# A change to a kernel

A Trainium2 kernel in raw Bass for eight cores. Each change is traced through the code before it is run; then its result is given, and at the end why.

## The inputs

From the reference program:

~~~python
kernel_name = 'mk_adaln_d1_jaxref_1024_270b5f'
~~~

The reference program's inputs, by name, type and shape, before any split over the cores:

~~~text
L0_attn_hidden_states: float32 [8, 2048, 1024]
L0_attn_Wq: float32 [1024, 1024]
L0_attn_Wk: float32 [1024, 1024]
L0_attn_Wv: float32 [1024, 1024]
L0_attn_conv_q: float32 [1024, 4]
L0_attn_conv_k: float32 [1024, 4]
L0_attn_conv_v: float32 [1024, 4]
L0_attn_Wb: float32 [1024, 4]
L0_attn_fir_short: float32 [4, 256, 3]
L0_attn_fir_long: float32 [4, 256, 31]
L0_attn_Wg: float32 [1024, 4]
L0_attn_bg: float32 [4]
L0_attn_Wl: float32 [1024, 12]
L0_attn_bl: float32 [12]
L0_attn_log_temp: float32 [4]
L0_attn_rms_w: float32 [256]
L0_attn_Wo: float32 [1024, 1024]
L0_ffn_weight: float32 [1024, 1024]
L0_ffn_aux_weight1: float32 [1024, 1024]
L0_ffn_aux_weight2: float32 [1024, 1024]
L0_ffn_bias: float32 [1024]
L0_c: float32 [8, 1024]
L0_wmod: float32 [1024, 6144]
~~~

## The kernel

This version passes the check below. Parts that the changes do not touch are left out, as marked.

~~~python
import numpy as np
import ml_dtypes
from collections import namedtuple
from contextlib import ExitStack
import concourse.bass as bass
import concourse.mybir as mybir
from concourse.bass_utils import run_bass_kernel_spmd
F32 = mybir.dt.float32
BF16 = mybir.dt.bfloat16
AF = mybir.ActivationFunctionType
ALU = mybir.AluOpType
AXL = mybir.AxisListType
BF = ml_dtypes.bfloat16
L = 2048
D = 1024
H = 4
NC = 16
NBLK = 8
NOF = 4
KINDS = ("k", "q", "v")
CB = dict(eye=0, md=128, ui=256, fa=384, fb=512, f64=640, ia=768, ic=896, one=1024, ones3=1028,
          ml=1156, mb=1284, ist=1412)
CB_W = 1444
CF = dict(mhalf=0, ebase=8, one=14)
CF_W = 16
# ... lines 26 to 93 left out
def _prep_core_inputs(ins, bidx, consts):
# ... lines 95 to 117 left out
    m["small"] = np.concatenate(
        [np.tile(b20, (128, 2)), np.tile(g("L0_attn_log_temp"), (128, 1)),
         col8(np.tile(g("L0_attn_rms_w"), 4))], axis=1)
# ... lines 121 to 124 left out
Need = namedtuple("Need", "key")
Step = namedtuple("Step", "opts after ring nbanks first sem land")
class Queue:
    def __init__(self, name, sem):
        self.name = name
        self.sem = sem
        self.count = 0
        self.at = 0.0
        self.passed = {}
class Slots:
    def __init__(self, bufs):
        self.free = [(0.0, i, b, None) for i, b in enumerate(bufs)]
        self.n = len(bufs)
    def give(self, buf, tok):
        self.n += 1
        self.free.append((tok.at, self.n, buf, tok))
        self.free.sort(key=lambda s: s[:2])
    def ready(self, n):
        return self.free[n - 1][0] if len(self.free) >= n else None
    def take(self, n):
        got, self.free = self.free[:n], self.free[n:]
        return got
class Share:
    def __init__(self, pool, cap):
        self.pool = pool
        self.cap = cap
    def give(self, buf, tok):
        self.cap += 1
        self.pool.give(buf, tok)
    def ready(self, n):
        return self.pool.ready(n) if n <= self.cap else None
    def take(self, n):
        self.cap -= n
        return self.pool.take(n)
class Program:
    HOP = 120.0
    PIPE = 160.0
    SLACK = 150.0
    def __init__(self, queues, target, e):
        self.q = queues
        self.target = target
        self.e = e
        self.board = {}
        self.dma_at = 0.0
        self.values = {}
    def post(self, *key_tok):
        assert key_tok[:-1] not in self.board, key_tok[:-1]
        self.board[key_tok[:-1]] = key_tok[-1]
    def start_of(self, step, name):
        q = self.q[name]
        t = q.at
        for tok in step.after:
            t = max(t, tok.at + self.HOP)
        if step.ring is not None:
            t = max(t, step.ring.ready(step.nbanks) + self.HOP)
        return t
# ... lines 181 to 183 left out
        after = list(step.after)
        banks = None
# ... lines 186 to 264 left out
def mmw(n):
    return max(56.0, 4.0 + 0.43 * n)
def build_nc():
    nc = bass.Bass("TRN2", target_bir_lowering=False)
    din = {}
    def dram(name, shape, dt=F32, kind="ExternalInput"):
        din[name] = nc.dram_tensor(name, shape, dt, kind=kind).ap()
        return din[name]
# ... lines 273 to 293 left out
    with stack:
        def sb(name, cols, dt=BF16, parts=128, on=stack):
            return on.enter_context(nc.sbuf_tensor(name, [parts, cols], dt))
        def sem(name):
            return stack.enter_context(nc.semaphore(name))
        eng_sem = {n: sem("s_" + n) for n in ("tensor", "vector", "scalar", "gpsimd", "sync")}
        def st(eng, after, emits, work, first=0.0, ring=None, nbanks=1):
            return Step({eng: (emits, work)}, [t for t in after if t is not None], ring, nbanks, first, None, 0.0)
        def either(after, vec, vwork, act, awork, first=0.0):
            return Step({"vector": (vec, vwork), "scalar": (act, awork)},
                        [t for t in after if t is not None], None, 1, first, None, 0.0)
        def dma(eng, sm, after, emits, nbytes, first=0.0):
            return Step({eng: (emits, 60.0 if eng == "sync" else 600.0)}, [t for t in after if t is not None],
                        None, 1, first, sm, nbytes / 330.0)
        def evac(after, out, src, n, first=0.0):
            return either(after, [lambda e: e.tensor_copy(out, src)], 160 + 1.04 * n,
                          [lambda e: e.copy(out, src)], 155 + 0.84 * n, first)
# ... lines 311 to 320 left out
        modc = sb("modc", 32, F32)
# ... lines 322 to 331 left out
        kst = [sb("kst%d" % i, 2048) for i in range(2)]
        C = lambda name, n=128: cb[:, CB[name]:CB[name] + n]
        eye = C("eye")
        one11 = cf[0:1, CF["one"]:CF["one"] + 1]
        pro = ExitStack()
        with pro:
            P_ = lambda name, cols, dt=BF16, parts=128: sb(name, cols, dt, parts, pro)
# ... lines 339 to 357 left out
        E = sb("E", 1024)
        NN = sb("NN", 1024)
        Tst = [sb("Tst%d" % i, 512) for i in range(2)]
        gt = [sb("gt%d" % i, 192, F32) for i in range(2)]
        S = sb("S", 2048)
        ktm = sb("ktm", 1024)
        att = sb("att", 512)
        Xb = sb("X", 1024)
# ... lines 366 to 372 left out
        with pa:
            A = lambda name, cols, dt=BF16, parts=128: sb(name, cols, dt, parts, pa)
            wv_sb = A("wv_sb", 8192)
            cdiag = A("cdiag", 96 * 128)
            xs = [A("xs%d" % i, 1024, F32) for i in range(2)]
            xn = [A("xn%d" % i, 1024) for i in range(2)]
            lnst = [A("lnst%d" % i, 34, F32) for i in range(2)]
            hb = [A("h%d" % i, 2048) for i in range(2)]
            zb = {k: A("z_" + k, 8 * 260) for k in KINDS}
        pc_ = ExitStack()
        with pc_:
            B = lambda name, cols, dt=BF16, parts=128: sb(name, cols, dt, parts, pc_)
            gb_rep = B("gb_rep", 1024, F32)
            xf = [B("xf%d" % i, 1024, F32) for i in range(4)]
            ofm = [B("ofm%d" % i, 1024) for i in range(NOF)]
            xn2 = [B("xn2_%d" % i, 1024) for i in range(2)]
            h2 = [B("h2_%d" % i, 1024) for i in range(2)]
            th = [B("th%d" % i, 1024, F32) for i in range(2)]
            bst = [B("bst%d" % i, 40, F32) for i in range(2)]
            brow3 = B("brow3", 1024, BF16, 3)
        dn = [stack.enter_context(nc.psum_tensor("ps%d" % i, [128, 512], F32)) for i in range(8)]
        block = stack.enter_context(nc.Block())
        s_c = sem("s_consts")
        s_fl = sem("s_fir")
        s_pool = {n: sem("s_" + n) for n in ("wbgl", "w2a", "w2b", "w1a", "w1b", "w3a", "w3b", "sa", "ca",
                                             "wk0", "wk1", "wq0", "wq1", "wv0", "wv1", "wo")}
        s_x = [sem("s_x%d" % i) for i in range(2)]
        s_o = sem("s_o")
        s_rd = sem("s_rd")
        s_bf = sem("s_bf")
        s_rep = sem("s_rep")
        s_w = sem("s_w123")
        s_mst = sem("s_mst")
        s_of = [sem("s_of%d" % i) for i in range(NOF)]
        s_xf = [sem("s_xf%d" % i) for i in range(4)]
        s_out = [sem("s_out%d" % i) for i in range(4)]
        s_row = [sem("s_row%d" % i) for i in range(2)]
        s_wl = sem("s_wl")
        def bview(bank):
            return bank.bitcast(BF16)
        def weave(target, handle):
            queues = {n: Queue(n, s) for n, s in eng_sem.items()}
            prog = Program(queues, target, handle)
            post = prog.post
            banks = Slots([d[:, :] for d in dn])
            ring = Share(banks, 8)
            ring_v = Share(banks, 2)
            ring_x = Share(banks, 2)
            ring_l = Share(banks, 1)
            ring_i = Share(banks, 3)
            ring_p = Share(banks, 2)
# ... lines 424 to 430 left out
            def loads():
                tok = yield dma("sync", s_c, [], [
                    lambda e: e.dma_start(cb[:], din["cb"][:, :]),
                    lambda e: e.dma_start(cf[:], din["cf"][:, :]),
                    lambda e: e.dma_start(small[:], din["small"][:, :]),
                    lambda e: e.dma_start(convw[:], din["convw"][:, :]),
                    lambda e: e.dma_start(ccol[:], din["ccol"][:, :]),
                ], 5e5, 1e6)
                post("consts", tok)
                flight = [None, None]
                def load(n, out, src, nb, after=()):
                    t = yield dma("gpsimd", s_pool[n], list(after) + [flight[0]],
                                  [lambda e: e.dma_start(out, src)], nb, 1e5)
                    flight[:] = [flight[1], t]
                    return t
# ... lines 446 to 515 left out
            def row_of(v, half, src, tok, after_row):
                c = yield Need(("cfm",))
                mm = yield st("tensor", [tok, c], lambda b: [
                    (lambda e, g=g: e.matmul(b[0:1, :], cfm[:, g:g + 1], src(g), start=(g == 0), stop=(g == 7)))
                    for g in range(8)], 8 * mmw(512), ring=ring)
                post("row_mm", v, half, mm)
                row = rowb[:, 0:512]
                ev = yield evac([mm] + after_row, row, mm.banks[0][0:1, :], 512)
                ring.give(mm.banks[0], ev)
                return row, ev
            def col_of(v, half, row, ev, plus):
                mm = yield st("tensor", [ev], lambda b: [
                    (lambda e, i=i: e.matmul(b[:, i:i + 1], row[0:1, 128 * i:128 * (i + 1)], one11, start=True, stop=True))
                    for i in range(4)], 500, ring=ring)
                o = 8 * v + 4 * half
                e2 = yield st("vector", [mm], [lambda e, b=mm.banks[0]: e.tensor_scalar(
                    modc[:, o:o + 4], b[:, 0:4], plus, None, ALU.add)], 160)
                ring.give(mm.banks[0], e2)
                return mm, e2
            def mod_front():
                free = []
                for v, name in ((0, "sa"), (1, "ca")):
                    tok = yield Need((name,))
                    src = (wq_sb, wv_sb)[v]
                    for half in range(2):
                        row, ev = yield from row_of(v, half, lambda g: src[:, 1024 * g + 512 * half:1024 * g + 512 * half + 512],
                                                    tok, free)
                        mm, e2 = yield from col_of(v, half, row, ev, float(v))
                        free = [mm]
                        post("mod", v, half, e2)
                post("rowfree", mm)
# ... lines 547 to 591 left out
            def w123():
                last = []
                ws = {("w2", 0): ("w2a",), ("w2", 1): ("w2b",), ("w1", 0): ("w1a",), ("w1", 1): ("w1b",)}
                for half, e0 in ((0, 0), (1, 0), (0, 4), (1, 4)):
                    a = yield Need(ws[("w2", e0 // 4)])
                    b_ = yield Need(ws[("w1", half)])
                    for eb_ in range(e0, e0 + 4):
                        mm = yield st("tensor", [a, b_], lambda b, eb_=eb_, half=half: [
                            (lambda e, g=g: e.matmul(
                                b[:, :], w2_sb[:, 1024 * g + 128 * eb_:1024 * g + 128 * (eb_ + 1)],
                                w1t_sb[:, 1024 * g + 512 * half:1024 * g + 512 * half + 512],
                                start=(g == 0), stop=(g == 7))) for g in range(8)], 8 * mmw(512), -600, ring=ring)
                        ev = yield evac([mm], w12t[:, 1024 * eb_ + 512 * half:1024 * eb_ + 512 * half + 512], mm.banks[0], 512)
                        ring.give(mm.banks[0], ev)
                        last.append(ev)
                outs = []
                for half in range(2):
                    t3 = yield Need(("w3a",) if half == 0 else ("w3b",))
                    for cblk in range(8):
                        mm = yield st("tensor", [t3] + last, lambda b, cblk=cblk, half=half: [
                            (lambda e, g=g: e.matmul(
                                b[:, :], w12t[:, 1024 * g + 128 * cblk:1024 * g + 128 * (cblk + 1)],
                                w3_sb[:, 1024 * g + 512 * half:1024 * g + 512 * half + 512],
                                start=(g == 0), stop=(g == 7))) for g in range(8)], 8 * mmw(512), -600, ring=ring)
                        ev = yield evac([mm], w2_sb[:, 1024 * cblk + 512 * half:1024 * cblk + 512 * half + 512], mm.banks[0], 512)
                        ring.give(mm.banks[0], ev)
                        outs.append(ev)
                t = yield dma("sync", s_w, outs, [lambda e: e.dma_start(w123_d[:, :], w2_sb[:])], 2e6)
                post("w123_mm", mm)
                post("w123_done", t)
            def ln():
                for b in range(NBLK):
                    app = []
                    for i in range(2):
                        n = 2 * b + i
                        fr = prog.board.get(("x_used", n - 2))
                        ld = yield dma("sync", s_x[i], [fr], [lambda e, n=n, i=i: e.dma_start(xs[i][:], x_r[n, :, :])], 5e5)
                        app.append(ld)
                    s = lnst[b % 2]
                    toks = []
                    for i in range(2):
                        t = yield st("vector", [app[i]] + ([prog.board[("ln_app", b - 2)]] if b >= 2 else []), [
                            (lambda e, i=i, hf=hf: e.bn_stats(s[:, 12 * i + 6 * hf:12 * i + 6 * hf + 6],
                                                              xs[i][:, 512 * hf:512 * (hf + 1)])) for hf in range(2)], 1350)
                        toks.append(t)
                    t = yield st("vector", toks, [
                        (lambda e, i=i: e.bn_aggr(s[:, 24 + 2 * i:26 + 2 * i], s[:, 12 * i:12 * i + 12])) for i in range(2)], 340)
                    t = yield st("vector", [t], [lambda e: e.tensor_scalar(
                        s[:, 28:30], s[:, 25:29:2], 1e-5, None, ALU.add)], 160)
                    t = yield st("gpsimd", [t], [lambda e: e.tensor_tensor(
                        s[:, 30:32], s[:, 28:30], cf[:, 0:2], ALU.pow)], 600)
                    tn = yield st("vector", [t], [lambda e: e.scalar_tensor_tensor(
                        s[:, 32:34], s[:, 24:28:2], -1.0, s[:, 30:32], ALU.mult, ALU.mult)], 160)
                    trd = [prog.board.get(("xn_used", b - 1))]
                    if b >= 1:
                        trd = [(yield Need(("xn_used", b - 1)))]
                    ap = []
                    for i in range(2):
                        u = yield either([t, tn] + trd, [lambda e, i=i: e.tensor_scalar(
                            xn[i][:], xs[i][:], s[:, 24 + 2 * i:25 + 2 * i], s[:, 30 + i:31 + i], ALU.subtract, ALU.mult)], 830,
                            [lambda e, i=i: e.activation(xn[i][:], xs[i][:], AF.Identity, bias=s[:, 32 + i:33 + i],
                                                         scale=s[:, 30 + i:31 + i])], 1240)
                        post("x_used", 2 * b + i, u)
                        ap.append(u)
                    post("ln_app", b, ap[1])
                    mods = []
                    for v in range(2):
                        for half in range(2):
                            mods.append((yield Need(("mod", v, half))))
                    hfree = []
                    if b >= 2:
                        for k in KINDS:
                            hfree.append((yield Need(("proj_mm", k, b - 2))))
                        hfree.append((yield Need(("bgl_mm", b - 2))))
                    hv = hb[b % 2]
                    evs = []
                    for q4 in range(2):
                        mm = yield st("tensor", ap, lambda bk, q4=q4: [
                            (lambda e, g=g, i=i: e.transpose(
                                bview(bk)[:, 256 * (g % 4) + 128 * i:256 * (g % 4) + 128 * (i + 1)],
                                xn[i][:, 128 * g:128 * (g + 1)], eye))
                            for g in range(4 * q4, 4 * q4 + 4) for i in range(2)], 8 * mmw(128), 500, ring=ring)
                        bk = mm.banks[0]
                        sl = [(g, hv[:, 256 * g:256 * (g + 1)], bview(bk)[:, 256 * (g % 4):256 * (g % 4 + 1)],
                               modc[:, 8 + g:9 + g], modc[:, g:g + 1]) for g in range(4 * q4, 4 * q4 + 4)]
                        ev = yield either(
                            [mm] + mods + hfree,
                            [(lambda e, o=o, s_=s_, a=a, c=c: e.tensor_scalar(o, s_, a, c, ALU.mult, ALU.add))
                             for _, o, s_, a, c in sl], 4 * 405,
                            [(lambda e, o=o, s_=s_, a=a, c=c: e.activation(o, s_, AF.Identity, bias=c, scale=a))
                             for _, o, s_, a, c in sl], 4 * 550, 300)
                        ring.give(bk, ev)
                        evs.append(ev)
                    post("xn_used", b, mm)
                    post("h", b, evs)
            wsb = {"k": wk_sb, "q": wq_sb, "v": wv_sb}
            def proj():
                for b in range(NBLK):
                    hv = hb[b % 2]
                    h_ok = yield Need(("h", b))
                    for k in KINDS:
                        wt = wsb[k]
                        zv = zb[k][:].rearrange("p (m t) -> p m t", m=8)
                        for p in range(4):
                            w_ok = yield Need(("w" + k, p // 2))
                            zfree = []
                            if b > 0:
                                zfree = [(yield Need(("conv_mm", k, b - 1))), (yield Need(("z_head", k, b)))]
                            bk = None
                            for i in range(2):
                                for g4 in (0, 4):
                                    part = lambda bk: [
                                        (lambda e, g=g: e.matmul(
                                            bk[:, 256 * i:256 * (i + 1)],
                                            wt[:, 2048 * p + 256 * g + 128 * i:2048 * p + 256 * g + 128 * (i + 1)],
                                            hv[:, 256 * g:256 * (g + 1)], start=(g == 0), stop=(g == 7)))
                                        for g in range(g4, g4 + 4)]
                                    if bk is None:
                                        mm = yield st("tensor", h_ok + [w_ok], part, 4 * mmw(256), -300, ring=ring_p)
                                        bk = mm.banks[0]
                                    else:
                                        mm = yield st("tensor", h_ok + [w_ok], part(bk), 4 * mmw(256), -300)
                            ev = yield evac([mm] + zfree, zv[:, 2 * p:2 * p + 2, 4:260],
                                            bk.rearrange("p (m t) -> p m t", m=2), 512, 200)
                            ring_p.give(bk, ev)
                            post("z", k, b, p, ev)
                        post("proj_mm", k, b, mm)
            def conv():
                for b in range(NBLK):
                    for ki, k in enumerate(KINDS):
                        zv = zb[k][:].rearrange("p (m t) -> p m t", m=8)
# ... lines 723 to 878 left out
                def spread(j, src, after):
                    t = yield st("vector", after, [lambda e: e.tensor_tensor(
                        E[:, 512 * j:512 * (j + 1)].rearrange("p (h b t) -> p h b t", h=4, b=4),
                        src.unsqueeze(2).broadcast_to([128, 4, 4, 32]), mb, ALU.mult)], 425, 800)
                    return t
# ... lines 884 to 1038 left out
            def spectra():
                flt = yield Need(("filters",))
                for n in range(NC):
# ... lines 1042 to 1044 left out
                    for nm, mat, fw, dst, src in (("a", "fa", 0, y1, vt), ("b", "fb", 1, y2, vt), ("c", "f64", 2, yc, eb)):
                        fwt = (fwa, fwb, fwc)[fw]
                        sofs = vts if nm != "c" else [(yield Need(("e_ok", n)))]
                        for half in range(2):
                            fwk = yield Need(("fw", fw, half))
                            mm = yield st("tensor", sofs, lambda bk, half=half, src=src, mat=mat: [lambda e: e.matmul(
                                bk[:, :], C(mat), src[:, 512 * half:512 * (half + 1)], start=True, stop=True)],
                                mmw(512), ring=ring_x)
                            post("xf_mm", n, nm, half, (mm, [fwk] + yfree, dst, fwt))
# ... lines 1054 to 1056 left out
            def products():
                for n in range(NC):
                    ys = {}
                    for nm in "abc":
                        for half in range(2):
                            mm, after, dst, fwt = yield Need(("xf_mm", n, nm, half))
                            bk = mm.banks[0]
                            t = yield st("vector", [mm] + after, [lambda e: e.tensor_tensor(
                                dst[:, 512 * half:512 * (half + 1)], bk, fwt[:, 512 * half:512 * (half + 1)], ALU.mult)], 690)
                            ring_x.give(bk, t)
                            ys[nm, half] = t
                    post("ys", n, ys)
            def longs():
                for n in range(NC):
# ... lines 1071 to 1074 left out
                    for half in range(2):
# ... lines 1076 to 1082 left out
                        t = yield st("vector", [mm] + sm, [
                            (lambda e, h=h, bk=bk: e.scalar_tensor_tensor(
                                mos[n % 2][:, 256 * h:256 * (h + 1)], bk[:, 256 * (h % 2):256 * (h % 2 + 1)],
                                ex[:, c, h, 2:3], m01[h][:], ALU.mult, ALU.add)) for h in (2 * half, 2 * half + 1)], 960)
                        ring_l.give(bk, t)
                        post("mfin", n, 2 * half, t)
                        post("mfin", n, 2 * half + 1, t)
                        mfs.append(t)
                    post("l_mm", n, mm)
                    post("vmix", n, mfs[-1])
                    post("m", n, mfs)
            def bfront():
                for n in range(NC):
                    b, c = divmod(n, 2)
                    kv = lambda m: kst[b % 2][:, 1024 * c + 128 * m:1024 * c + 128 * (m + 1)]
                    qv = lambda m: qst[b % 2][:, 1024 * c + 128 * m:1024 * c + 128 * (m + 1)]
                    fk = yield Need(("fm", "k", b))
                    mm = yield st("tensor", [fk], lambda tb: [
                        (lambda e, m=m: e.transpose(bview(tb)[:, 128 * m:128 * (m + 1)], kv(m), eye))
                        for m in range(8)], 8 * mmw(128), -100, ring=ring)
                    post("kt_mm", n, mm)
                    tb = mm.banks[0]
                    fr = [(yield Need(("su_mm", n - 1)))] if n >= 1 else [(yield Need(("w123_done",)))]
                    t = yield either([mm] + fr, [lambda e: e.tensor_copy(ktm[:], bview(tb))], 691,
                                     [lambda e: e.copy(ktm[:], bview(tb))], 1000)
                    ring.give(tb, t)
                    post("ktm", n, t)
                    fq = yield Need(("fm", "q", b))
                    mm = yield st("tensor", [fk, fq], lambda bk: [
                        (lambda e, h=h, d=d: e.matmul(bk[:, 128 * h:128 * (h + 1)], kv(2 * h + d), qv(2 * h + d),
                                                      start=(d == 0), stop=(d == 1)))
                        for h in range(4) for d in range(2)], 8 * mmw(128), -100, ring=ring)
                    post("att_mm", n, mm)
                    bk = mm.banks[0]
                    fr = [(yield Need(("o_mm", n - 1)))] if n >= 1 else []
                    t = yield st("vector", [mm] + fr, [lambda e: e.tensor_tensor(
                        att[:].rearrange("p (h t) -> p h t", h=4), bk.rearrange("p (h t) -> p h t", h=4),
                        C("ui").unsqueeze(1).broadcast_to([128, 4, 128]), ALU.mult)], 690)
                    ring.give(bk, t)
                    post("att", n, t)
            def recur():
                s_ok = []
                su = None
                for n in range(NC):
                    b, c = divmod(n, 2)
                    kv = lambda m: kst[b % 2][:, 1024 * c + 128 * m:1024 * c + 128 * (m + 1)]
                    qv = lambda m: qst[b % 2][:, 1024 * c + 128 * m:1024 * c + 128 * (m + 1)]
                    fk = yield Need(("fm", "k", b))
                    vb = yield Need(("vb_ok", n))
                    T_ok = yield Need(("T", n))
                    xts = []
                    if n > 0:
                        for p in range(2):
                            mm = yield st("tensor", [fk] + s_ok, lambda bk, p=p: [
                                (lambda e, h=h, d=d: e.matmul(
                                    bk[:, 256 * (h % 2):256 * (h % 2 + 1)], kv(2 * h + d),
                                    S[:, 512 * h + 256 * d:512 * h + 256 * (d + 1)], start=(d == 0), stop=(d == 1)))
                                for h in (2 * p, 2 * p + 1) for d in range(2)], 4 * mmw(256), 1500, ring=ring_r)
                            bk = mm.banks[0]
                            t = yield st("vector", [mm, vb, ymm], [
                                (lambda e, h=h, bk=bk: e.scalar_tensor_tensor(
                                    Xb[:, 256 * h:256 * (h + 1)], bk[:, 256 * (h % 2):256 * (h % 2 + 1)],
                                    nbt[:, 4 * n + h:4 * n + h + 1], vbs[n % 2][:, 256 * h:256 * (h + 1)],
                                    ALU.mult, ALU.add)) for h in (2 * p, 2 * p + 1)], 960, 1500)
                            ring_r.give(bk, t)
                            xts.append(t)
                        post("ks_mm", n, mm)
                        post("x_tok", n, xts[1])
                        X = Xb
                        fq = yield Need(("fm", "q", b))
                        qs = yield st("tensor", [fq] + s_ok, lambda b0, b1: [
                            (lambda e, h=h, d=d, bk=(b0, b1)[h // 2]: e.matmul(
                                bk[:, 256 * (h % 2):256 * (h % 2 + 1)], qv(2 * h + d),
                                S[:, 512 * h + 256 * d:512 * h + 256 * (d + 1)], start=(h % 2 == 0 and d == 0),
                                stop=False, skip_group_check=True))
                            for h in range(4) for d in range(2)], 8 * mmw(256), 1000, ring=ring_q, nbanks=2)
                        post("qs_mm", n, qs)
                    else:
                        xts = [vb, vb]
                        X = vbs[0]
# ... lines 1163 to 1228 left out
            def norm_of_outputs():
                obn = ob[:].bitcast(BF16)
                last = []
                for n in range(NC):
# ... lines 1233 to 1237 left out
                    t = yield st("vector", [t], [lambda e: e.tensor_scalar(
                        ost[:, 4:8], ost[:, 0:4], 256e-5, None, ALU.add)], 160, 300)
                    t = yield st("gpsimd", [t], [lambda e: e.tensor_tensor(ost[:, 8:12], ost[:, 4:8], cf[:, 0:4], ALU.pow)],
                                 1015, 600)
                    t = yield st("scalar", [t], [lambda e: e.mul(obn[:, 0:256], ob[:, 0:256], ost[:, 8:9])], 506, 100)
                    for hs in ((1,), (2, 3)):
                        t = yield either([t], [(lambda e, h=h: e.tensor_scalar(
                            obn[:, 256 * h:256 * (h + 1)], ob[:, 256 * h:256 * (h + 1)], ost[:, 8 + h:9 + h], None, ALU.mult))
                            for h in hs], 500 * len(hs),
                            [(lambda e, h=h: e.mul(obn[:, 256 * h:256 * (h + 1)], ob[:, 256 * h:256 * (h + 1)],
                                                   ost[:, 8 + h:9 + h])) for h in hs], 506 * len(hs), 100)
                    last = [t]
                    t = yield dma("sync", s_o, [t], [lambda e: e.dma_start(o_d[n, :, :], obn[:, 0:1024])], 2.5e5)
                    post("o_sp", n, t)
            def next_weights():
                rest = []
                for v in (2, 4, 3, 5):
                    for i in range(4):
                        rest.append((yield Need(("mrest", v, i))))
                rp = yield dma("sync", s_rep, rest, [
                    lambda e: e.dma_start(ga_rep, row_d[0:1, :].broadcast_to([128, 1024]))], 5e5)
                post("ga", rp)
                kd = yield Need(("proj_mm", "k", NBLK - 1))
                wo_ok = yield dma("gpsimd", s_pool["wo"], [kd], [lambda e: e.dma_start(wk_sb[:], din["wo"][:, :])], 4e6)
                for g in range(8):
                    t = yield st("vector", [wo_ok, rp], [lambda e: e.scalar_tensor_tensor(
                        wk_sb[:, 1024 * g:1024 * (g + 1)], wk_sb[:, 1024 * g:1024 * (g + 1)], rmsw16[:, g:g + 1],
                        ga_rep, ALU.mult, ALU.mult)], 1220)
                post("wo_f", t)
            def next_product():
                qd = yield Need(("proj_mm", "q", NBLK - 1))
                wd = yield Need(("w123_done",))
                w_ok = yield dma("sync", s_wl, [qd, wd], [lambda e: e.dma_start(wq_sb[:], w123_d[:, :])], 2e6)
                rest = []
                for v in (2, 4, 3, 5):
                    for i in range(4):
                        rest.append((yield Need(("mrest", v, i))))
                xu = [(yield Need(("x_used", 2 * NBLK - 2))), (yield Need(("x_used", 2 * NBLK - 1)))]
                late = []
                for key in [("conv_mm", "k", NBLK - 1), ("xn_used", NBLK - 1), ("proj_mm", "v", NBLK - 2), ("bgl_mm", NBLK - 2)]:
                    late.append((yield Need(key)))
                biasf = zb["k"][0:1, 0:2048].bitcast(F32)
                brow, brow2 = xs[0][0:1, :], xs[1][0:1, :]
                bh = [hb[0][0:1, 0:1024], hb[0][0:1, 1024:2048], xn[0][0:1, :]]
                bl = yield dma("sync", s_bf, late, [lambda e: e.dma_start(biasf, din["biasf"][:, :])], 4e3)
                toks = []
                for half in range(2):
                    mm = yield st("tensor", [w_ok] + rest, lambda bk, half=half: [
                        (lambda e, g=g: e.matmul(bk[0:1, :], sbc[:, g:g + 1],
                                                 wq_sb[:, 1024 * g + 512 * half:1024 * g + 512 * half + 512],
                                                 start=(g == 0), stop=(g == 7))) for g in range(8)],
                        8 * mmw(512), ring=ring)
                    t = yield st("vector", [mm, bl] + xu + late, [lambda e, half=half, b=mm.banks[0]: e.tensor_tensor(
                        brow[:, 512 * half:512 * (half + 1)], biasf[:, 512 * half:512 * (half + 1)], b[0:1, :], ALU.add)], 690)
                    ring.give(mm.banks[0], t)
                    toks.append(t)
                sbmm = mm
                src = brow
                for i in range(3):
                    t = yield st("scalar", toks, [lambda e, i=i, src=src: e.copy(bh[i], src)], 1000)
                    if i < 2:
                        dst = (brow2, brow)[i]
                        t = yield st("vector", [t], [lambda e, i=i, src=src, dst=dst: e.tensor_tensor(
                            dst, src, bh[i], ALU.subtract)], 1200)
                        src = dst
                    toks = [t]
                for g in range(8):
                    t = yield st("vector", [sbmm, w_ok] + rest, [lambda e: e.tensor_scalar(
                        wq_sb[:, 1024 * g:1024 * (g + 1)], wq_sb[:, 1024 * g:1024 * (g + 1)],
                        modc[:, 24 + g:25 + g], None, ALU.mult)], 430)
                post("w123_f", t)
                over = []
                for key in [("proj_mm", "v", NBLK - 1), ("bgl_mm", NBLK - 1), ("xn_used", NBLK - 1)] + [
                        ("conv_mm", k, NBLK - 1) for k in KINDS]:
                    over.append((yield Need(key)))
                t = yield dma("sync", s_rd, toks + over, [
                    (lambda e, i=i: e.dma_start(brow3[i:i + 1, :], bh[i])) for i in range(3)], 6e3)
                over.append(t)
                post("over", over)
                rp = yield dma("sync", s_rep, over + [(yield Need(("ga",)))], [
                    lambda e: e.dma_start(gb_rep[:], row_d[1:2, :].broadcast_to([128, 1024]))], 5e5)
                post("rep", rp)
            def cloads():
                over = yield Need(("over",))
                for n in range(NC):
                    i, j = n % NOF, n % 4
                    sp = yield Need(("o_sp", n))
                    after = over if n < NOF else [(yield Need(("wo_mm", n - NOF)))]
                    t = yield dma("sync", s_of[i], after + [sp], [lambda e: e.dma_start(
                        ofm[i][:].rearrange("p (m t) -> p m t", m=8), o_d[n, :, :], transpose=True)], 5e5)
                    post("ofm", n, t)
                    after = over if n < 4 else [(yield Need(("out", n - 4)))]
                    t = yield dma("sync", s_xf[j], after, [lambda e: e.dma_start(xf[j][:], x_r[n, :, :])], 5e5)
                    post("xf", n, t)
            def output():
# ... lines 1333 to 1344 left out
            def ln2a():
                for n in range(NC):
                    x = xf[n % 4]
                    bs = bst[n % 2]
                    fr = [(yield Need(("xn2", n - 2)))] if n >= 2 else []
                    xts, sts = [], []
                    for half in range(2):
                        mm, xt = yield Need(("wo_half", n, half))
                        t2 = yield st("vector", [mm, xt], [lambda e, half=half, b=mm.banks[0]: e.tensor_tensor(
                            x[:, 512 * half:512 * (half + 1)], x[:, 512 * half:512 * (half + 1)], b, ALU.add)], 690)
                        ring.give(mm.banks[0], t2)
                        xts.append(t2)
                        t = yield st("vector", [t2] + fr, [lambda e, half=half: e.bn_stats(
                            bs[:, 12 + 6 * half:18 + 6 * half], x[:, 512 * half:512 * (half + 1)])], 680)
                        sts.append(t)
                    post("x2", n, xts)
                    t = yield st("vector", sts, [lambda e: e.bn_aggr(bs[:, 24:26], bs[:, 12:24])], 170)
                    t = yield st("vector", [t], [lambda e: e.tensor_scalar(bs[:, 26:27], bs[:, 25:26], 1e-5, None, ALU.add)], 160)
                    post("lnvar", n, t)
            def ln2b():
                over = yield Need(("over",))
                for n in range(NC):
                    x = xf[n % 4]
                    bs = bst[n % 2]
                    t = yield Need(("lnvar", n))
                    t = yield st("gpsimd", [t], [lambda e: e.tensor_tensor(bs[:, 27:28], bs[:, 26:27], cf[:, 0:1], ALU.pow)], 500, 2000)
                    fr = [(yield Need(("h2t", n - 2)))] if n >= 2 else over
                    tn = yield st("vector", [t], [lambda e: e.scalar_tensor_tensor(
                        bs[:, 28:29], bs[:, 24:25], -1.0, bs[:, 27:28], ALU.mult, ALU.mult)], 160)
                    t = yield either([t, tn] + fr, [lambda e: e.tensor_scalar(
                        xn2[n % 2][:], x[:], bs[:, 24:25], bs[:, 27:28], ALU.subtract, ALU.mult)], 830,
                        [lambda e: e.activation(xn2[n % 2][:], x[:], AF.Identity, bias=bs[:, 28:29],
                                                scale=bs[:, 27:28])], 1240)
                    post("xn2", n, t)
                    mm = yield st("tensor", [t], lambda tb: [
                        (lambda e, m=m: e.transpose(bview(tb)[:, 128 * m:128 * (m + 1)],
                                                    xn2[n % 2][:, 128 * m:128 * (m + 1)], eye))
                        for m in range(8)], 8 * mmw(128), 300, ring=ring)
                    post("h2t", n, mm)
                    tb = mm.banks[0]
                    fr = [(yield Need(("f_mm", n - 2)))] if n >= 2 else over
                    t = yield either([mm] + fr, [lambda e: e.tensor_copy(h2[n % 2][:], bview(tb))], 691,
                                     [lambda e: e.copy(h2[n % 2][:], bview(tb))], 1000)
                    ring.give(tb, t)
                    post("h2", n, t)
            def ffn():
                wf = [(yield Need(("w123_f",)))] + (yield Need(("over",)))
                for n in range(NC):
                    t = yield Need(("h2", n))
                    for half in range(2):
                        mm = yield st("tensor", [t] + wf, lambda bk, half=half: [
                            (lambda e, g=g: e.matmul(
                                bk[:, :], h2[n % 2][:, 128 * g:128 * (g + 1)],
                                wq_sb[:, 1024 * g + 512 * half:1024 * g + 512 * half + 512], start=(g == 0), stop=False))
                            for g in range(8)] + [lambda e: e.matmul(
                                bk[:, :], cb[0:3, CB["ones3"]:CB["ones3"] + 128], brow3[:, 512 * half:512 * (half + 1)],
                                start=False, stop=True)], 9 * mmw(512), ring=ring)
                        post("f_half", n, half, mm)
                    post("f_mm", n, mm)
            def final():
                rp = yield Need(("rep",))
                over = yield Need(("over",))
                for n in range(NC):
                    x = xf[n % 4]
                    xts = yield Need(("x2", n))
                    ths = []
                    thf = [(yield Need(("fin", n - 2)))] if n >= 2 else over
                    for half in range(2):
                        mm = yield Need(("f_half", n, half))
# ... lines 1414 to 1418 left out
            def residual():
                rp = yield Need(("rep",))
                for n in range(NC):
                    x = xf[n % 4]
                    xts = yield Need(("x2", n))
                    ths = yield Need(("th", n))
                    t3 = yield st("vector", ths + [rp], [lambda e: e.tensor_tensor(
                        th[n % 2][:], th[n % 2][:], gb_rep[:], ALU.mult)], 1150)
                    t4 = yield st("vector", [t3] + xts, [lambda e: e.tensor_tensor(x[:], x[:], th[n % 2][:], ALU.add)], 1150)
                    post("fin", n, t4)
                    t = yield dma("sync", s_out[n % 4], [t4], [lambda e, n=n: e.dma_start(out_r[n, :, :], x[:])], 5e5)
                    post("out", n, t)
            prog.run([loads(), setup(), filters(), mod_front(), w123(), ln(), recur(), outs_of_recurrence(), norm_of_outputs(), inverse(),
                      gates(), bfront(), vtokens(), mixing(), vscaled(),
                      spectra(), products(), longs(), conv(), proj(), mod_rest(), next_weights(), next_product(), cloads(),
                      output(), ln2a(), ln2b(), ffn(), final(), residual()])
            outs = [prog.board[("out", n)] for n in range(NC - 4, NC)]
            if target == "sync":
                for t in outs:
                    handle.wait_ge(t.sem, t.value)
        @block.tensor
        def _(e):
            weave("tensor", e)
        @block.vector
        def _(e):
            weave("vector", e)
        @block.scalar
        def _(e):
            weave("scalar", e)
        @block.gpsimd
        def _(e):
            weave("gpsimd", e)
        @block.sync
        def _(e):
            weave("sync", e)
    return nc
def kernel(**inputs):
    consts = _build_consts()
    nc = build_nc()
    in_maps = [_prep_core_inputs(inputs, b, consts) for b in range(8)]
    res = run_bass_kernel_spmd(nc, in_maps, core_ids=list(range(8)))
    return np.stack([r["out"] for r in res.results], axis=0).reshape(8, L, D)
~~~

## The check

Each version is built for the chip and then run in the instruction-level simulator with its race detector on. The run must end, and the outputs must be finite and agree with the reference within bounds. A version can fail by a data race, a semaphore race, a deadlock, NaN or inf, wrong values, a read of memory that it has not written, or a refusal by the build. The simulator fills memory that was never written with NaN and refuses most reads of bytes that still belong to an earlier tile.

## Change 1, to the kernel above

~~~diff
--- before.py
+++ after.py
@@ -385,8 +385,8 @@
             gb_rep = B("gb_rep", 1024, F32)
             xf = [B("xf%d" % i, 1024, F32) for i in range(4)]
             ofm = [B("ofm%d" % i, 1024) for i in range(NOF)]
-            xn2 = [B("xn2_%d" % i, 1024) for i in range(2)]
-            h2 = [B("h2_%d" % i, 1024) for i in range(2)]
+            xn2 = [B("xn2_%d" % i, 1024) for i in range(3)]
+            h2 = [B("h2_%d" % i, 1024) for i in range(3)]
             th = [B("th%d" % i, 1024, F32) for i in range(2)]
             bst = [B("bst%d" % i, 40, F32) for i in range(2)]
             brow3 = B("brow3", 1024, BF16, 3)
@@ -408,6 +408,9 @@
         s_out = [sem("s_out%d" % i) for i in range(4)]
         s_row = [sem("s_row%d" % i) for i in range(2)]
         s_wl = sem("s_wl")
+        s_kt = sem("s_kt")
+        s_h = [sem("s_h%d" % i) for i in range(4)]
+        s_h2 = [sem("s_h2%d" % i) for i in range(3)]
         def bview(bank):
             return bank.bitcast(BF16)
         def weave(target, handle):
@@ -642,9 +645,9 @@
                         s[:, 30:32], s[:, 28:30], cf[:, 0:2], ALU.pow)], 600)
                     tn = yield st("vector", [t], [lambda e: e.scalar_tensor_tensor(
                         s[:, 32:34], s[:, 24:28:2], -1.0, s[:, 30:32], ALU.mult, ALU.mult)], 160)
-                    trd = [prog.board.get(("xn_used", b - 1))]
+                    trd = []
                     if b >= 1:
-                        trd = [(yield Need(("xn_used", b - 1)))]
+                        trd = yield Need(("xn_used", b - 1))
                     ap = []
                     for i in range(2):
                         u = yield either([t, tn] + trd, [lambda e, i=i: e.tensor_scalar(
@@ -664,25 +667,20 @@
                             hfree.append((yield Need(("proj_mm", k, b - 2))))
                         hfree.append((yield Need(("bgl_mm", b - 2))))
                     hv = hb[b % 2]
+                    turned = []
+                    for i in range(2):
+                        u = yield dma("sync", s_h[2 * (b % 2) + i], [ap[i]] + hfree, [lambda e, i=i: e.dma_start(
+                            hv.rearrange("p (g t) -> p g t", g=8)[:, :, 128 * i:128 * (i + 1)], xn[i][:], transpose=True)], 2.5e5)
+                        turned.append(u)
+                    post("xn_used", b, turned)
                     evs = []
                     for q4 in range(2):
-                        mm = yield st("tensor", ap, lambda bk, q4=q4: [
-                            (lambda e, g=g, i=i: e.transpose(
-                                bview(bk)[:, 256 * (g % 4) + 128 * i:256 * (g % 4) + 128 * (i + 1)],
-                                xn[i][:, 128 * g:128 * (g + 1)], eye))
-                            for g in range(4 * q4, 4 * q4 + 4) for i in range(2)], 8 * mmw(128), 500, ring=ring)
-                        bk = mm.banks[0]
-                        sl = [(g, hv[:, 256 * g:256 * (g + 1)], bview(bk)[:, 256 * (g % 4):256 * (g % 4 + 1)],
-                               modc[:, 8 + g:9 + g], modc[:, g:g + 1]) for g in range(4 * q4, 4 * q4 + 4)]
-                        ev = yield either(
-                            [mm] + mods + hfree,
-                            [(lambda e, o=o, s_=s_, a=a, c=c: e.tensor_scalar(o, s_, a, c, ALU.mult, ALU.add))
-                             for _, o, s_, a, c in sl], 4 * 405,
-                            [(lambda e, o=o, s_=s_, a=a, c=c: e.activation(o, s_, AF.Identity, bias=c, scale=a))
-                             for _, o, s_, a, c in sl], 4 * 550, 300)
-                        ring.give(bk, ev)
+                        sl = [(g, hv[:, 256 * g:256 * (g + 1)], modc[:, 8 + g:9 + g], modc[:, g:g + 1])
+                              for g in range(4 * q4, 4 * q4 + 4)]
+                        ev = yield st("vector", turned + mods, [
+                            (lambda e, o=o, a=a, c=c: e.tensor_scalar(o, o, a, c, ALU.mult, ALU.add))
+                            for _, o, a, c in sl], 4 * 200, 300)
                         evs.append(ev)
-                    post("xn_used", b, mm)
                     post("h", b, evs)
             wsb = {"k": wk_sb, "q": wq_sb, "v": wv_sb}
             def proj():
@@ -1097,15 +1095,11 @@
                     kv = lambda m: kst[b % 2][:, 1024 * c + 128 * m:1024 * c + 128 * (m + 1)]
                     qv = lambda m: qst[b % 2][:, 1024 * c + 128 * m:1024 * c + 128 * (m + 1)]
                     fk = yield Need(("fm", "k", b))
-                    mm = yield st("tensor", [fk], lambda tb: [
-                        (lambda e, m=m: e.transpose(bview(tb)[:, 128 * m:128 * (m + 1)], kv(m), eye))
-                        for m in range(8)], 8 * mmw(128), -100, ring=ring)
-                    post("kt_mm", n, mm)
-                    tb = mm.banks[0]
                     fr = [(yield Need(("su_mm", n - 1)))] if n >= 1 else [(yield Need(("w123_done",)))]
-                    t = yield either([mm] + fr, [lambda e: e.tensor_copy(ktm[:], bview(tb))], 691,
-                                     [lambda e: e.copy(ktm[:], bview(tb))], 1000)
-                    ring.give(tb, t)
+                    t = yield dma("sync", s_kt, [fk] + fr, [lambda e: e.dma_start(
+                        ktm[:].rearrange("p (m t) -> p m t", m=8), kst[b % 2][:, 1024 * c:1024 * (c + 1)],
+                        transpose=True)], 2.5e5)
+                    post("kt_mm", n, t)
                     post("ktm", n, t)
                     fq = yield Need(("fm", "q", b))
                     mm = yield st("tensor", [fk, fq], lambda bk: [
@@ -1274,8 +1268,9 @@
                         rest.append((yield Need(("mrest", v, i))))
                 xu = [(yield Need(("x_used", 2 * NBLK - 2))), (yield Need(("x_used", 2 * NBLK - 1)))]
                 late = []
-                for key in [("conv_mm", "k", NBLK - 1), ("xn_used", NBLK - 1), ("proj_mm", "v", NBLK - 2), ("bgl_mm", NBLK - 2)]:
+                for key in [("conv_mm", "k", NBLK - 1), ("proj_mm", "v", NBLK - 2), ("bgl_mm", NBLK - 2)]:
                     late.append((yield Need(key)))
+                late += yield Need(("xn_used", NBLK - 1))
                 biasf = zb["k"][0:1, 0:2048].bitcast(F32)
                 brow, brow2 = xs[0][0:1, :], xs[1][0:1, :]
                 bh = [hb[0][0:1, 0:1024], hb[0][0:1, 1024:2048], xn[0][0:1, :]]
@@ -1307,9 +1302,10 @@
                         modc[:, 24 + g:25 + g], None, ALU.mult)], 430)
                 post("w123_f", t)
                 over = []
-                for key in [("proj_mm", "v", NBLK - 1), ("bgl_mm", NBLK - 1), ("xn_used", NBLK - 1)] + [
+                for key in [("proj_mm", "v", NBLK - 1), ("bgl_mm", NBLK - 1)] + [
                         ("conv_mm", k, NBLK - 1) for k in KINDS]:
                     over.append((yield Need(key)))
+                over += yield Need(("xn_used", NBLK - 1))
                 t = yield dma("sync", s_rd, toks + over, [
                     (lambda e, i=i: e.dma_start(brow3[i:i + 1, :], bh[i])) for i in range(3)], 6e3)
                 over.append(t)
@@ -1368,24 +1364,18 @@
                     bs = bst[n % 2]
                     t = yield Need(("lnvar", n))
                     t = yield st("gpsimd", [t], [lambda e: e.tensor_tensor(bs[:, 27:28], bs[:, 26:27], cf[:, 0:1], ALU.pow)], 500, 2000)
-                    fr = [(yield Need(("h2t", n - 2)))] if n >= 2 else over
+                    fr = [(yield Need(("h2t", n - 3)))] if n >= 3 else over
                     tn = yield st("vector", [t], [lambda e: e.scalar_tensor_tensor(
                         bs[:, 28:29], bs[:, 24:25], -1.0, bs[:, 27:28], ALU.mult, ALU.mult)], 160)
                     t = yield either([t, tn] + fr, [lambda e: e.tensor_scalar(
-                        xn2[n % 2][:], x[:], bs[:, 24:25], bs[:, 27:28], ALU.subtract, ALU.mult)], 830,
-                        [lambda e: e.activation(xn2[n % 2][:], x[:], AF.Identity, bias=bs[:, 28:29],
+                        xn2[n % 3][:], x[:], bs[:, 24:25], bs[:, 27:28], ALU.subtract, ALU.mult)], 830,
+                        [lambda e: e.activation(xn2[n % 3][:], x[:], AF.Identity, bias=bs[:, 28:29],
                                                 scale=bs[:, 27:28])], 1240)
                     post("xn2", n, t)
-                    mm = yield st("tensor", [t], lambda tb: [
-                        (lambda e, m=m: e.transpose(bview(tb)[:, 128 * m:128 * (m + 1)],
-                                                    xn2[n % 2][:, 128 * m:128 * (m + 1)], eye))
-                        for m in range(8)], 8 * mmw(128), 300, ring=ring)
-                    post("h2t", n, mm)
-                    tb = mm.banks[0]
-                    fr = [(yield Need(("f_mm", n - 2)))] if n >= 2 else over
-                    t = yield either([mm] + fr, [lambda e: e.tensor_copy(h2[n % 2][:], bview(tb))], 691,
-                                     [lambda e: e.copy(h2[n % 2][:], bview(tb))], 1000)
-                    ring.give(tb, t)
+                    fr = [(yield Need(("f_mm", n - 3)))] if n >= 3 else over
+                    t = yield dma("sync", s_h2[n % 3], [t] + fr, [lambda e: e.dma_start(
+                        h2[n % 3][:].rearrange("p (m t) -> p m t", m=8), xn2[n % 3][:], transpose=True)], 2.5e5)
+                    post("h2t", n, t)
                     post("h2", n, t)
             def ffn():
                 wf = [(yield Need(("w123_f",)))] + (yield Need(("over",)))
@@ -1394,7 +1384,7 @@
                     for half in range(2):
                         mm = yield st("tensor", [t] + wf, lambda bk, half=half: [
                             (lambda e, g=g: e.matmul(
-                                bk[:, :], h2[n % 2][:, 128 * g:128 * (g + 1)],
+                                bk[:, :], h2[n % 3][:, 128 * g:128 * (g + 1)],
                                 wq_sb[:, 1024 * g + 512 * half:1024 * g + 512 * half + 512], start=(g == 0), stop=False))
                             for g in range(8)] + [lambda e: e.matmul(
                                 bk[:, :], cb[0:3, CB["ones3"]:CB["ones3"] + 128], brow3[:, 512 * half:512 * (half + 1)],
~~~

### Trace

1. The diff in order.
- `xn2` and `h2` go from two buffers to three, each [128, 1024] BF16, inside `pc_`.
- New semaphores are `s_kt`, `s_h[0..3]` and `s_h2[0..2]`.
- `ln`: `xn_used` becomes a list of tokens. Two DMA transposes per block write `hb[b % 2]` directly, and the scale and shift then run in place on the vector engine.
- `bfront`: `ktm` is filled by a DMA transpose from `kst`, with no bank and no evacuation.
- `next_product`: `late` and `over` take the `xn_used` list.
- `ln2b` and `ffn`: index `n % 3`, with `h2` filled by a DMA transpose.

2. `ln` transposes, b = 0. `hfree` is empty, and `xn[i]` is written by the step whose token is `ap[i]`. The DMA waits on it and writes columns 128i to 128i+127 of each 256-column group of `hb[0]`. The two DMAs write disjoint columns. The in-place `tensor_scalar` waits on `turned`, both tokens, plus `mods`. At b = 1, `trd` is the list from b = 0, so neither `xn` buffer is rewritten before its read ends. At b = 2, `hfree` holds `proj_mm` of k, q and v and `bgl_mm` for b = 0, so `hb[0]` is free. The last trip, b = 7, follows the same lines with b = 5. `hb` is closed by `[ap[i]] + hfree`.

3. Can two in-flight DMAs share one of the new semaphores? `s_h[0]` is used at b = 0, 2, 4 and 6. The b = 2 issue waits on `proj_mm` of b = 0, which waited on `h` of b = 0, which waited on the full count. `s_kt` at n waits on `su_mm` of n - 1; the code producing that token is left out, and it is the reader of `ktm`, as the old buffer guard required. `s_h2[n % 3]` at n = 3 waits on `f_mm` 0, after `h2` 0. Each count is consumed before the next increment is issued.

4. Operand rules. The Trainium skill's DMA page wants an HWDGE issuer, an SBUF destination, a 2-byte dtype and 32-byte alignment. All three sites use `"sync"` and BF16, and offsets are multiples of 256 bytes. Every printed transpose goes out on SP, `cloads` included, so only one transposing stream exists and the two-stream corruption does not arise. `hv.rearrange` is called on the handle rather than on `hv[:]`; the printed lines do not decide whether the handle carries that method, though the language's own example calls `tensor.rearrange`.

5. `bfront`. `fr` for n = 0 is `w123_done`, kept; for n = 8 it is `su_mm` 7. `kst` is read by the DMA after `fk`, and `kt_mm` now names the DMA token, so any reuse guard on it waits for the read to end. `su_mm` n - 1 does not depend on `kt_mm` n in the printed lines, so no cycle shows.

6. `ln2b` and `ffn`, n = 0, 1, 2: `over` guards both buffers. At n = 3 `h2t` 0 frees `xn2[0]` and `f_mm` 0 frees `h2[0]`; n = 15 uses slot 0 after n = 12. The `ffn` read uses the same `n % 3`. Rotation agrees.

7. Where do the grown buffers lie? `pa` closes before `pc_` opens, and both allocate from the same point, so `pc_` overlays `pa`. Bytes per partition from that common base:
- `pa`: `wv_sb` 0 to 16384, `cdiag` to 40960, `xs` to 49152, `xn[0]` 49152 to 51200, `xn[1]` to 53248, then `lnst`, `hb`, `zb`, ending near 74192.
- `pc_` before: `gb_rep` to 4096, `xf` to 20480, `ofm` to 28672, `xn2` to 32768, `h2` to 36864, `th` to 45056, `bst` to 45376, `brow3` 45376 to 47424.
- `pc_` after: `xn2` to 34816, `h2` to 40960, `th` to 49152, `bst` to 49472, `brow3` 49472 to 51520.

The total, 51520, stays below that of `pa`, so space is no matter. What changed is the bytes beneath each name.

8. Do the shifted buffers keep their guards? `xn2` and `h2` lie over `cdiag`, whose last readers are the `conv_mm` keys in `over`. `th` lies over `xs`, and its first uses wait on `over`. `bst` lies over `xn[0]`; its first write follows the `xf` load, which waits on `over`, and `over` includes the brow3 DMA token. All those hold. `brow3` remains: it is written before `over` is complete.

9. The writer of `brow3` is one step: `e.dma_start(brow3[i:i + 1, :], bh[i])) for i in range(3)`, waiting on `toks + over`. Its sources are `bh = [hb[0][0:1, 0:1024], hb[0][0:1, 1024:2048], xn[0][0:1, :]]`.
- i = 0 writes partition 0, bytes 49472 to 51520.
- i = 1 writes partition 1 and i = 2 writes partition 2, same bytes.
- i = 2 reads `xn[0]` in partition 0, bytes 49152 to 51200.

So the write of i = 0 and the read of i = 2 share partition 0, bytes 49472 to 51200, which is 1728 bytes. A padding of `bst` to a larger alignment moves the start by some tens of bytes and leaves the overlap.

10. Is anything between those two DMAs? The three lambdas form one step, and the waits in `after` belong to the step; the printed lines put no wait inside it. The Trainium skill's DMA page states that DMAs through one engine or queue are not ordered against each other except by a completion semaphore. The token for `s_rd` is taken only after all three. Hence the write by i = 0 and the read by i = 2 are unordered. In the passing layout `brow3` lay in `xs[1]`, whose row `brow2` was last read before the `toks` of this step, and no source shared those bytes.

11. Would queue order rescue it? If i = 0 landed first, i = 2 would copy the leading bias part, shifted by 160 elements, in place of the small third remainder, so even strict order gives a spoiled bias row. The order that keeps the value needs i = 2 to read first, against its issue order.

12. Weighing. Steps 2, 3, 5 and 6 close. Step 9 is a conflict on every schedule, because the addresses are fixed and no wait separates the DMAs. A detector that follows semaphores should name it before the output comparison; wrong bias values are the second-ranked outcome, and a refusal over `hv.rearrange` a distant third. The main uncertainty is the allocator reusing the closed region from its base in order, which the nested stacks indicate. The forecast is a data race between the brow3 row DMAs on `xn[0]`.

Verdict before the run: it fails with a data race (chance of passing: 8 in 100).

### Result

The version failed with a data race.

~~~text
RaceCondition: Single-core race (core 0)
READ(xn0) without proper synchronization with prior op WRITE(brow3) that updates s_rd to 16, but this READ only waited on s_rd >= 0. Both are SDMA packets (numbered per (queue, engine) ring, over the whole run, in the order their producers registered them): prior is packets on HWDGE queue of SP (qSPDynamicHW) engines 0,1,2,3,4,5,6,7,8,9,10,11,12,13,14,15 (#84 on engine 0); current is packets on HWDGE queue of SP (qSPDynamicHW) engines 0,1,2,3,4,5,6,7,8,9,10,11,12,13,14,15 (#86 on engine 0): the two DMAs spray these bytes over their engines differently (or the simulator does not know which engi [cut]
Prior Instruction I-11117 :  SP DMACopy out=[dt.bfloat16@brow3_set:[[1024, 1], [64, 16], [1, 64]]] in=[dt.bfloat16@h0_set:[[2048, 1], [64, 16], [1, 64]]] queue=qSPDynamicHW mode=Copy oob_is_err=True cce_op=AluOpType.bypass single_packet=False ant_dge_precooked=False  update:S[s_rd]+=16
Current Instruction I-11119 :  SP DMACopy out=[dt.bfloat16@brow3_set+2048:[[1024, 1], [64, 16], [1, 64]]] in=[dt.bfloat16@xn0_set:[[1024, 1], [64, 16], [1, 64]]] queue=qSPDynamicHW mode=Copy oob_is_err=True cce_op=AluOpType.bypass single_packet=False ant_dge_precooked=False  update:S[s_rd]+=16
~~~

## Trying a fix

Steps 9 and 10 found this fault. I-11117 is the i = 0 write of `brow3`, I-11119 the i = 2 read of `xn0`; both only add to `s_rd`, and the read waited for 0. `brow3` needs bytes clear of `bh`; over `xs[0]`, `toks` and `over` guard it.

~~~diff
--- before.py
+++ after.py
@@ -388,7 +388,7 @@
             xn2 = [B("xn2_%d" % i, 1024) for i in range(3)]
             h2 = [B("h2_%d" % i, 1024) for i in range(3)]
+            brow3 = B("brow3", 1024, BF16, 3)
             th = [B("th%d" % i, 1024, F32) for i in range(2)]
             bst = [B("bst%d" % i, 40, F32) for i in range(2)]
-            brow3 = B("brow3", 1024, BF16, 3)
         dn = [stack.enter_context(nc.psum_tensor("ps%d" % i, [128, 512], F32)) for i in range(8)]
         block = stack.enter_context(nc.Block())
~~~

`brow3` moves to bytes 40960 to 43008, inside `xs[0]`, whose last row reader is the scalar copy in `toks`. The total stays 51520. `th` now reaches into `xn[0]` and `bst` lies over `xn[1]`; the final `over` covers their transposes and the `s_rd` reads. The left-out lines of `final` probably use `thf`. A later fault in the `ln2b` transposes may still be hidden, but the printed guards close. Chance of passing: 84 in 100.

The patched version passed the check.

The run confirms that the new order of `brow3` passes with no race reported; the patched version was not run on a chip. It cures the fault: the written rows and the `bh` sources no longer share bytes. No wait is added, and the three buffers of `xn2` and `h2` stay. The forecast guessed that the left-out lines of `final` use `thf`; the first writes of `bst` likewise rest on left-out lines of `output`.

## Why change 1 failed

The deciding rule is on the Trainium skill's DMA page: only a completion semaphore orders a DMA's read behind an earlier DMA's write, not their queue. Before the change the layout alone protected these three DMAs, since no `bh` source lay under `brow3`.

A chip would likely be harmed (not run): if the write lands first, 864 of the 1024 elements of the third bias part are replaced.

The trace in hindsight. The forecast was right. Steps 7, 9 and 10 decided it and hold. The result settles the doubt in step 4 over `hv.rearrange`, since the program was built and ran as far as this DMA, and it bears out the allocator order assumed in step 12. Step 4 counted offsets inside the buffers, not the base of `hb`, which follows 272 bytes of `lnst`; padding there is not printed. Steps 3 and 5 lean on the unseen producer of `su_mm`, and step 8 on the unseen `conv`, on `output` for `bst` and on the left-out lines of `final` for `th`. The wrong values ranked second in step 12 would follow from the same overlap, which the patched version does not have.

To carry over. When buffers grow in a region laid over an earlier one, recompute the address of every later buffer, and check each against the old buffers that may still be read or written when it is first written. DMAs of one step have no wait between them, so none of them may read bytes that an earlier one of them writes.
